# A change to a kernel

A Trainium2 kernel in Tile for eight cores. Each change is traced through the code before it is run; then its result is given, and at the end why.

## The inputs

From the reference program:

~~~python
kernel_name = 'mk_flamingo_gated_d1_seqx_r4_173103'
~~~

The reference program's inputs, by name, type and shape, before any split over the cores:

~~~text
x: bfloat16 [32, 112, 256]
ctx_1024: bfloat16 [32, 375, 256]
g_xattn: bfloat16 [1]
g_ffn: bfloat16 [1]
L0_xattn_Wq: bfloat16 [64, 256]
L0_xattn_bq: bfloat16 [64]
L0_xattn_Wk: bfloat16 [64, 256]
L0_xattn_bk: bfloat16 [64]
L0_xattn_Wv: bfloat16 [256, 256]
L0_xattn_bv: bfloat16 [256]
L0_ffn_Wr: bfloat16 [256, 8]
L0_ffn_norm_w: bfloat16 [8, 256]
L0_ffn_Wg: bfloat16 [8, 256, 512]
L0_ffn_Wu: bfloat16 [8, 256, 512]
L0_ffn_Wd: bfloat16 [8, 512, 256]
L0_ffn_f_norm: bfloat16 [256]
L0_ffn_fWg: bfloat16 [256, 128]
L0_ffn_fWu: bfloat16 [256, 128]
L0_ffn_fWd: bfloat16 [128, 256]
~~~

## The kernel

This version passes the check below.

~~~python
from concourse import mybir
import concourse.bass as bass
from concourse.replica_groups import get_cc_xor_peer_info
import ml_dtypes
import numpy as np
ACT = mybir.ActivationFunctionType
OP = mybir.AluOpType
AX = mybir.AxisListType
F32 = mybir.dt.float32
BF = mybir.dt.bfloat16
I32 = mybir.dt.int32
NB, S, D, SK, E, F = 4, 112, 256, 375, 8, 512
T = NB * S
KJ, KP = 3, 125
CAP = 1024.0
SLOTS = 16
LAG = 3
GROUPS = [list(range(8))]
def input_shard_spec():
    ax = ("core_a", "core_b", "hbm")
    return {"x": (ax, None, None), "ctx_1024": (ax, None, None)}
def _consts():
    b = np.zeros((128, 128 + 112 + 32 + 3 + 32 + 64), np.float32)
    b[:, :128] = np.eye(128)
    b[:112, 128:240] = np.triu(np.ones((112, 112)), 1)
    b[:32, 240:272] = np.tril(np.ones((32, 32)), -1)
    i = np.arange(32)
    b[:32, 272:275] = np.stack([i % 8, i // 8, i + 1], 1)
    b[:, 275:307] = 31 - np.arange(32)
    b[:, 307:371] = (np.arange(8)[None, :] < np.arange(8)[:, None]).astype(np.float32).reshape(-1)
    return b.astype(ml_dtypes.bfloat16)
def kernel(tc, ins, outs):
    nc = tc.nc
    out = outs[0]
    pid = nc.gpsimd.partition_id()
    v, a, g, t, sy = nc.vector, nc.scalar, nc.gpsimd, nc.tensor, nc.sync
    cb_np = _consts()
    cb_d = nc.inline_tensor(cb_np, name="cbf")
    with tc.sbuf_pool(name="c", bufs=1) as cp, tc.sbuf_pool(name="w", bufs=2) as wp, tc.psum_pool(
        name="ps", bufs=1
    ) as pp:
        def psA(shape, dt=F32):
            return pp.tile(shape, dt, tag="A", bufs=2, name="psA")
        def psB(shape, dt=F32):
            return pp.tile(shape, dt, tag="B", bufs=2, name="psB")
        def psT(shape, dt=BF):
            return pp.tile(shape, dt, tag="T", bufs=2, name="pT")
        def psTf(shape):
            return psT(shape, F32)
        xs = cp.tile([S, NB, D], BF, name="xs")
        cb = cp.tile([128, cb_np.shape[1]], BF, name="cb")
        ctx = cp.tile([KP, NB, KJ, D], BF, name="ctx")
        wqk = cp.tile([64, 2, D], BF, name="wqk")
        bqk = cp.tile([64, 2], BF, name="bqk")
        wv = cp.tile([128, 2, D], BF, name="wv")
        bvb = cp.tile([KP, D], BF, name="bvb")
        gg = cp.tile([128, 2], BF, name="gg")
        wr = cp.tile([128, 2, E], BF, name="wr")
        nw9 = cp.tile([9, D], BF, name="nw9")
        fg = cp.tile([128, 2, 128], BF, name="fg")
        fu = cp.tile([128, 2, 128], BF, name="fu")
        fd = cp.tile([128, D], BF, name="fd")
        def load_ctx(b):
            sy.dma_start(out=ctx[:, b], in_=ins["ctx_1024"][b].rearrange("(p j) d -> p j d", j=KJ))
        sy.dma_start(out=xs[:], in_=ins["x"][:].rearrange("b s d -> s b d"))
        a.dma_start(out=cb[:], in_=cb_d[:, :])
        load_ctx(0)
        a.dma_start(out=wqk[:, 1, :], in_=ins["L0_xattn_Wk"][:, :])
        sy.dma_start(out=wqk[:, 0, :], in_=ins["L0_xattn_Wq"][:, :])
        load_ctx(1)
        g.dma_start(out=gg[:, 0:1], in_=ins["g_xattn"][:].partition_broadcast(128))
        g.dma_start(out=bqk[:, 1:2], in_=ins["L0_xattn_bk"][:].unsqueeze(1))
        g.dma_start(out=bqk[:, 0:1], in_=ins["L0_xattn_bq"][:].unsqueeze(1))
        load_ctx(2)
        load_ctx(3)
        g.dma_start(out=gg[:, 1:2], in_=ins["g_ffn"][:].partition_broadcast(128))
        wgu = cp.tile([128, E, 2048], BF, name="wgu")
        wd = cp.tile([128, E, 1024], BF, name="wd")
        wgu5 = wgu[:].rearrange("p e (k g f) -> p e k g f", k=2, g=2)
        sides = [
            lambda: sy.dma_start(out=wv[:], in_=ins["L0_xattn_Wv"][:].rearrange("(k p) d -> p k d", p=128)),
            lambda: sy.dma_start(out=bvb[:], in_=ins["L0_xattn_bv"][:].partition_broadcast(KP)),
            lambda: sy.dma_start(out=nw9[0:8, :], in_=ins["L0_ffn_norm_w"][:, :]),
            lambda: sy.dma_start(out=nw9[8:9, :], in_=ins["L0_ffn_f_norm"][:].unsqueeze(0)),
            lambda: sy.dma_start(out=wr[:], in_=ins["L0_ffn_Wr"][:].rearrange("(p k) e -> p k e", k=2)),
            lambda: sy.dma_start(out=fg[:], in_=ins["L0_ffn_fWg"][:].rearrange("(p k) f -> p k f", k=2)),
            lambda: sy.dma_start(out=fu[:], in_=ins["L0_ffn_fWu"][:].rearrange("(p k) f -> p k f", k=2)),
            lambda: sy.dma_start(out=fd[:], in_=ins["L0_ffn_fWd"][:, :]),
        ]
        for e in range(E):
            for gu, w in ((0, "Wg"), (1, "Wu")):
                if sides:
                    sides.pop(0)()
                sy.dma_start(out=wgu5[:, e, :, gu, :], in_=ins[f"L0_ffn_{w}"][e].rearrange("(p k) f -> p k f", k=2))
        for e in range(E):
            sy.dma_start(out=wd[:, e].rearrange("p (f d) -> p f d", f=4), in_=ins["L0_ffn_Wd"][e].rearrange("(k p) f -> p k f", p=128))
        ident = cb[:, 0:128]
        lt = cb[:S, 128:240]
        lt32 = cb[:32, 240:272]
        desc = cb[:32, 272:275]
        iota = cb[:32, 275:307]
        rlt = cb[:S, 307:371].rearrange("p (a b) -> p a b", a=8)
        ones = cp.tile([S, 128], BF, name="ones")
        pw = cp.tile([S, 2], F32, name="pw")
        ev = cp.tile([S, 2, 2], F32, name="ev")
        y = pp.tile([S, NB, D], F32, name="y")
        yflat = y[:].rearrange("p b d -> p (b d)")
        dm = cp.tile([128, 384], BF, name="dm")
        v.memset(dm[:], 0.0)
        v.memset(ones[:], 1.0)
        v.memset(pw[:], -0.5)
        for i, c in enumerate((1.0, 1.0 + 1e-6, 1e-5, 1e-11)):
            v.memset(ev[:, i // 2, i % 2 : i % 2 + 1], c)
        hot = cp.tile([1, 1], F32, name="hot")
        a.activation(hot[:], dm[0:1, 0:1], ACT.Sigmoid)
        def warm(n, src):
            w = src.shape[1]
            for _ in range(n):
                t.matmul(y[:, 0, 0:w], lhsT=dm[:, 0:S], rhs=src, start=True, stop=True, skip_group_check=True)
        def zero(q):
            t.matmul(yflat[:, q * 512 : (q + 1) * 512], lhsT=dm[:, 0:S], rhs=dm[:, 0:1].to_broadcast([128, 512]), start=True, stop=False, skip_group_check=True)
        def pad():
            t.matmul(y[:, 1, 0:256], lhsT=dm[:, 0:S], rhs=dm[:, 128:384], start=False, stop=False, skip_group_check=True)
        warm(16, dm[:, 128:384])
        with tc.manual_schedule(engines={mybir.EngineType.PE, mybir.EngineType.Activation, mybir.EngineType.DVE, mybir.EngineType.Pool}):
            st = cp.tile([S, NB, 6], F32, name="st")
            mv = cp.tile([S, NB, 2], F32, name="mv")
            rs = cp.tile([S, NB], F32, name="rs")
            xn = cp.tile([S, NB, D], BF, name="xn")
            wqkT = cp.tile([128, 2, 2, 64], BF, name="wqkT")
            ctxT = cp.tile([128, NB, 2, SK], BF, name="ctxT")
            kT = cp.tile([64, NB, SK], BF, name="kT")
            bqf = cp.tile([64, 2], F32, name="bqf")
            xnT = cp.tile([128, 2, T], BF, name="xnT")
            qT = cp.tile([64, T], BF, name="qT")
            tg = cp.tile([128, 2], F32, name="tg")
            wvT = cp.tile([128, 2, D], BF, name="wvT")
            nwT = cp.tile([128, 2, 9], F32, name="nwT")
            sg = cp.tile([KP, NB, KJ, S], BF, name="sg")
            sgs = cp.tile([KP, NB, S], BF, name="sgs")
            uT = cp.tile([128, NB, 2, S], BF, name="uT")
            x1 = cp.tile([S, NB, D], F32, name="x1")
            st2 = cp.tile([S, NB, 6], F32, name="st2")
            mv2 = cp.tile([S, NB, 2], F32, name="mv2")
            sc = cp.tile([S, NB, 2], F32, name="sc")
            h = cp.tile([S, NB, D], BF, name="h")
            hT = cp.tile([128, 2, NB, S], BF, name="hT")
            hf = cp.tile([128, 2, NB, S], BF, name="hf")
            L = cp.tile([S, NB, E], F32, name="L")
            ir = cp.tile([S, NB], F32, name="ir")
            hb = cp.tile([S, NB], F32, name="hb")
            m8 = cp.tile([S, NB, 8], F32, name="m8")
            def ctx_t(b, ps, copy):
                pt = ps([128, 2, KJ, 126], BF)
                for k in range(2):
                    for j in range(KJ):
                        t.transpose(pt[:, k, j, 0:KP], ctx[:, b, j, k * 128 : (k + 1) * 128], ident[:KP, :KP])
                copy(ctxT[:, b].rearrange("p k (j c) -> p k j c", j=KJ), pt[:, :, :, 0:KP])
            def kproj(b, ps, e=None):
                pk = ps([64, SK])
                for k in range(2):
                    t.matmul(pk[:], lhsT=wqkT[:, 1, k, :], rhs=ctxT[:, b, k, :], start=k == 0, stop=k == 1)
                if e is v:
                    v.tensor_scalar(kT[:, b, :], pk[:], bqf[:, 1:2], None, OP.add)
                else:
                    a.activation(kT[:, b, :], pk[:], ACT.Identity, bias=bqf[:, 1:2])
            for q in (0, 2):
                for b in (q, q + 1):
                    v.bn_stats(st[:, b], xs[:, b])
                for b in (q, q + 1):
                    v.bn_aggr(mv[:, b], st[:, b])
                v.tensor_scalar(rs[:, q : q + 2], mv[:, q : q + 2, 1], 1e-5, None, OP.add)
                g.tensor_tensor(rs[:, q : q + 2], rs[:, q : q + 2], pw[:], OP.pow)
                if q == 0:
                    g.tensor_copy(bqf[:], bqk[:])
            def xn_norm(q):
                for b in (q, q + 1):
                    v.tensor_scalar(xn[:, b], xs[:, b], mv[:, b, 0:1], rs[:, b : b + 1], OP.subtract, OP.mult)
            def xn_t(q, ps, copy):
                pt = ps([128, 2, 2 * S], BF)
                for b in range(2):
                    for k in range(2):
                        t.transpose(pt[:, k, b * S : (b + 1) * S], xn[:, q + b, k * 128 : (k + 1) * 128], ident[:S, :S])
                copy(xnT[:, :, q * S : (q + 2) * S], pt[:])
            def qproj(q, ps):
                pq = ps([64, 2 * S])
                r = slice(q * S, (q + 2) * S)
                for k in range(2):
                    t.matmul(pq[:], lhsT=wqkT[:, 0, k, :], rhs=xnT[:, k, r], start=k == 0, stop=k == 1)
                if q:
                    a.activation(qT[:, r], pq[:], ACT.Identity, bias=bqf[:, 0:1])
                else:
                    v.tensor_scalar(qT[:, r], pq[:], bqf[:, 0:1], None, OP.add)
            def scores(b):
                pz = (psA if b % 2 else psB)([KP, KJ, S])
                for j in range(KJ):
                    t.matmul(pz[:, j, :], lhsT=kT[:, b, j * KP : (j + 1) * KP], rhs=qT[:, b * S : (b + 1) * S], start=True, stop=True, skip_group_check=True)
                a.activation(sg[:, b], pz[:], ACT.Sigmoid, scale=0.125)
                g.tensor_tensor(sgs[:, b], sg[:, b, 0], sg[:, b, 1], OP.add)
                g.tensor_tensor(sgs[:, b], sgs[:, b], sg[:, b, 2], OP.add)
            ctx_t(0, psB, a.copy)
            pt = psT([128, 2, 2, 64])
            for i in (1, 0):
                for k in range(2):
                    t.transpose(pt[:, i, k, :], wqk[:, i, k * 128 : (k + 1) * 128], ident[:64, :64])
            v.tensor_copy(wqkT[:], pt[:])
            xn_norm(0)
            warm(2, dm[:, 128:384])
            ctx_t(1, psA, v.tensor_copy)
            xn_t(0, psB, v.tensor_copy)
            xn_norm(2)
            kproj(0, psTf)
            ctx_t(2, psA, v.tensor_copy)
            qproj(0, psB)
            xn_t(2, psT, a.copy)
            ctx_t(3, psT, v.tensor_copy)
            scores(0)
            a.activation(tg[:], gg[:], ACT.Tanh)
            g.tensor_scalar(bvb[:], bvb[:], tg[:KP, 0:1], None, OP.mult)
            kproj(1, psA)
            qproj(2, psTf)
            kproj(2, psTf, v)
            scores(1)
            px = []
            def attend(b):
                pu = psT([128, 2, S], F32)
                for k in range(2):
                    for j in range(KJ):
                        t.matmul(pu[:, k, :], lhsT=ctx[:, b, j, k * 128 : (k + 1) * 128], rhs=sg[:, b, j, :], start=(k == 0 and j == 0), stop=j == KJ - 1, skip_group_check=True)
                if b < 2:
                    v.tensor_scalar(uT[:, b], pu[:], tg[:, 0:1], None, OP.mult)
                else:
                    a.activation(uT[:, b], pu[:], ACT.Copy, scale=tg[:, 0:1])
            def project(b):
                p = (psA if b % 2 else psB)([S, D])
                px.append(p)
                t.matmul(p[:], lhsT=ident[:S, :S], rhs=xs[:, b], start=True, stop=False)
                t.matmul(p[:], lhsT=sgs[:, b], rhs=bvb[:], start=False, stop=False)
                for k in range(2):
                    t.matmul(p[:], lhsT=uT[:, b, k, :], rhs=wvT[:, k, :], start=False, stop=k == 1)
            def stats(b):
                v.bn_stats(st2[:, b], px[b][:])
                v.bn_aggr(mv2[:, b], st2[:, b])
                v.scalar_tensor_tensor(sc[:, b], ev[:, 0], mv2[:, b, 1:2], ev[:, 1], OP.mult, OP.add)
                g.tensor_tensor(sc[:, b], sc[:, b], pw[:], OP.pow)
            def norm(b):
                if b < 2:
                    v.scalar_tensor_tensor(hb[:, b : b + 1], mv2[:, b, 0:1], -1.0, sc[:, b, 1:2], OP.mult, OP.mult)
                    a.activation(h[:, b], px[b][:], ACT.Identity, scale=sc[:, b, 1:2], bias=hb[:, b : b + 1])
                else:
                    v.tensor_scalar(h[:, b], px[b][:], mv2[:, b, 0:1], sc[:, b, 1:2], OP.subtract, OP.mult)
            def turn(lo, hi, copy):
                p = psT([128, 2, hi - lo, S])
                for b in range(lo, hi):
                    if b > lo:
                        zero(0)
                        zero(1)
                    for k in range(2):
                        t.transpose(p[:, k, b - lo, :], h[:, b].rearrange("p (d k) -> p k d", k=2)[:, k], ident[:S, :S])
                copy(hT[:, :, lo:hi], p[:])
            kproj(3, psA, v)
            scores(2)
            attend(0)
            pt = psT([128, 2, D])
            for k in range(2):
                for o in range(2):
                    t.transpose(pt[:, k, o * 128 : (o + 1) * 128], wv[:, o, k * 128 : (k + 1) * 128], ident[:])
            v.tensor_copy(wvT[:], pt[:])
            scores(3)
            attend(1)
            project(0)
            attend(2)
            project(1)
            stats(0)
            attend(3)
            project(2)
            stats(1)
            project(3)
            norm(0)
            stats(2)
            norm(1)
            stats(3)
            zero(0)
            pt = psT([128, 2, 10])
            for k in range(2):
                t.transpose(pt[:, k, 0:9], nw9[:].rearrange("p (d k) -> p k d", k=2)[:, k], ident[:9, :9])
            v.tensor_copy(nwT[:], pt[:, :, 0:9])
            norm(2)
            turn(0, 2, a.copy)
            zero(0)
            zero(1)
            a.copy(x1[:, 0], px[0][:])
            a.copy(x1[:, 1], px[1][:])
            norm(3)
            def fall_h(q):
                for k in range(2):
                    v.tensor_scalar(hf[:, k, q : q + 2], hT[:, k, q : q + 2], nwT[:, k, 8:9], None, OP.mult)
            fall_h(0)
            turn(2, 3, a.copy)
            v.reciprocal(ir[:], sc[:, :, 1])
            v.tensor_tensor(ir[:], sc[:, :, 0], ir[:], OP.mult)
            zero(0)
            zero(1)
            a.copy(x1[:, 2], px[2][:])
            a.copy(x1[:, 3], px[3][:])
            pfg = psA([128, T])
            pfu = psB([128, T])
            def fall_gu(i):
                for k in range(2):
                    t.matmul((pfg, pfu)[i][:], lhsT=(fg, fu)[i][:, k, :], rhs=hf[:, k].rearrange("p b s -> p (b s)"), start=k == 0, stop=k == 1)
            pl = psT([S, NB, E], F32)
            turn(3, 4, v.tensor_copy)
            for b in range(NB):
                if b == NB - 1:
                    zero(0)
                for k in range(2):
                    t.matmul(pl[:, b], lhsT=hT[:, k, b, :], rhs=wr[:, k, :], start=k == 0, stop=k == 1, skip_group_check=True)
            fall_h(2)
            pad()
            fall_gu(0)
            fall_gu(1)
            v.tensor_tensor(L[:], pl[:], ir[:].unsqueeze(2).to_broadcast([S, NB, E]), OP.mult)
            for b in range(NB):
                v.max(m8[:, b], L[:, b])
            mask = cp.tile([S, NB, E], BF, name="mask")
            dl = cp.tile([S, NB, E], F32, name="dl")
            s1 = cp.tile([S, NB, E], F32, name="s1")
            s2 = cp.tile([S, NB, E], F32, name="s2")
            sm = cp.tile([S, NB], F32, name="sm")
            wz = cp.tile([S, 33], F32, name="wz")
            wt = wz[:, 1:33].rearrange("p (b e) -> p b e", b=NB)
            ws = cp.tile([S, NB], F32, name="ws")
            fl = cp.tile([32, 2], F32, name="fl")
            flb = cp.tile([32, 1], BF, name="flb")
            oh = cp.tile([32, 32], BF, name="oh")
            mine = cp.tile([128, E], F32, name="mine")
            every = cp.tile([128, 8, E], F32, name="every")
            loc = cp.tile([S, NB, E], F32, name="loc")
            par = cp.tile([1, 32, 3], I32, name="par")
            cnt = cp.tile([1, 1], I32, name="cnt")
            why = "the list holds only constants of desc, and zeros"
            def load_v(s):
                _, (er, br, wc) = nc.values_load_multi_w_load_instructions(s, engines=[mybir.EngineType.DVE], min_val=0, max_val=32, skip_runtime_bounds_check_because=why)
                er = nc.s_assert_within(er, 0, E - 1, skip_runtime_bounds_check_because=why)
                br = nc.s_assert_within(br, 0, NB - 1, skip_runtime_bounds_check_because=why)
                return er, br, wc
            def load_t(s):
                _, (ep, bp) = nc.values_load_multi_w_load_instructions(s, engines=[mybir.EngineType.PE], min_val=0, max_val=7, skip_runtime_bounds_check_because=why)
                return ep, nc.s_assert_within(bp, 0, NB - 1, skip_runtime_bounds_check_because=why)
            v.tensor_tensor(mask[:], L[:], m8[:, :, 1:2].to_broadcast([S, NB, E]), OP.is_ge)
            v.tensor_tensor(dl[:], L[:], m8[:, :, 0:1].to_broadcast([S, NB, E]), OP.subtract)
            a.activation(s1[:], dl[:], ACT.Sigmoid)
            a.activation(s2[:], dl[:], ACT.Sigmoid, scale=-1.0)
            pc = psT([32, 1], F32)
            t.matmul(pc[:], lhsT=mask[:].rearrange("p b e -> p (b e)"), rhs=ones[:, 0:1], start=True, stop=True)
            ptt = psT([128, E], F32)
            for b in range(NB):
                t.matmul(ptt[:], lhsT=ones[:], rhs=mask[:, b, :], start=b == 0, stop=b == NB - 1)
            v.tensor_scalar(flb[:], pc[:], 0.5, None, OP.is_ge)
            v.tensor_copy(fl[:, 0:1], flb[:])
            pad()
            pc = psT([32, 1], F32)
            t.matmul(pc[:], lhsT=lt32, rhs=flb[:], start=True, stop=True)
            v.tensor_copy(mine[:], ptt[:])
            v.tensor_copy(fl[:, 1:2], pc[:])
            v.tensor_scalar(oh[:], iota, fl[:, 1:2], fl[:, 0:1], OP.is_equal, OP.mult)
            pcn = psB([S, NB, E])
            t.matmul(pcn[:].rearrange("p b e -> p (b e)"), lhsT=lt, rhs=mask[:].rearrange("p b e -> p (b e)"), start=True, stop=False, skip_group_check=True)
            for b in range(NB - 1):
                n = NB - 1 - b
                t.matmul(pcn[:, b + 1 :, :], lhsT=ones[:, :S], rhs=mask[:, b : b + 1, :].to_broadcast([S, n, E]), start=False, stop=b == NB - 2, skip_group_check=True)
            with tc.collective(replica_groups=GROUPS, shared_outs=[every[:]], sems=1, stream="cnt") as cc:
                inc = cc.remote_dma_broadcast_einops(every[:], mine[:], remote_sem=cc.sems[0], repeat="R p f -> S p R f")
                cc.wait_inc(cc.sems[0], inc, acquire=[every[:]])
            a.copy(loc[:], pcn[:])
            zero(1)
            pc = psT([1, 4, 32], F32)
            for q in range(3):
                t.matmul(pc[:, q, :], lhsT=desc[:, q : q + 1], rhs=oh[:], start=True, stop=True, skip_group_check=True)
            t.matmul(pc[:, 3, 0:1], lhsT=flb[:], rhs=ones[:32, 0:1], start=True, stop=True, skip_group_check=True)
            v.tensor_copy(par[:].rearrange("p s q -> p q s"), pc[:, 0:3, :])
            pad()
            pad()
            def load_four(e):
                four = par[0:1, 32 - SLOTS : 36 - SLOTS, 0:3].rearrange("p s q -> p (s q)")
                _, r = nc.values_load_multi_w_load_instructions(four, engines=[e], min_val=0, max_val=32, skip_runtime_bounds_check_because=why)
                return [(nc.s_assert_within(r[q], 0, E - 1, skip_runtime_bounds_check_because=why), nc.s_assert_within(r[q + 1], 0, NB - 1, skip_runtime_bounds_check_because=why), r[q + 2]) for q in (0, 3, 6, 9)]
            first_t = load_four(mybir.EngineType.PE)
            first = load_four(mybir.EngineType.DVE)
            t.matmul(yflat[:, 0:32], lhsT=dm[:, 0:S], rhs=wgu[:, :, 0:2048:512], start=True, stop=False, skip_group_check=True)
            live = {}
            def scale(u):
                er, br, wc = first[u] if u < 4 else load_v(par[0:1, 32 - SLOTS + u, 0:3])
                hs = wp.tile([128, 2, S], BF, name="hs", bufs=3)
                scaled(er, br, hs)
                live[u] = wc, hs
            def scaled(er, br, hs):
                for k in range(2):
                    i = v.tensor_scalar(hs[:, k, :], hT[:, k, bass.ds(br, 1), :].rearrange("p b s -> p (b s)"), nwT[:, k, bass.ds(er, 1)], None, OP.mult)
                return i
            scale(0)
            scale(1)
            v.reciprocal(s2[:], s2[:])
            v.tensor_tensor(s1[:], s1[:], s2[:], OP.mult)
            v.tensor_copy(cnt[:], pc[:, 3, 0:1])
            v.memset(wz[:, 0:1], 0.0)
            v.tensor_reduce(sm[:], s1[:], AX.X, OP.add)
            v.tensor_tensor(s1[:], s1[:], mask[:], OP.mult)
            v.reciprocal(sm[:], sm[:])
            v.tensor_tensor(wt, s1[:], sm[:].unsqueeze(2).to_broadcast([S, NB, E]), OP.mult)
            v.tensor_reduce(ws[:], wt, AX.X, OP.add)
            def prepare(b):
                g.tensor_scalar(pre[:, b], x1[:, b], cA[:, b : b + 1], cB[:, b : b + 1], OP.mult, OP.add)
                g.tensor_scalar(fb[:, b], fb[:, b], ko[:, b : b + 1], None, OP.mult)
                g.tensor_tensor(pre[:, b], fb[:, b], pre[:, b], OP.add)
            def finish(b):
                v.scalar_tensor_tensor(ot[:S, b], y[:, b], kg[:, b : b + 1], pre[:, b], OP.mult, OP.add)
                for arm in tc.SwitchCoreId([mybir.EngineType.Pool], n=128):
                    r = arm.logical % 8
                    if r:
                        to = get_cc_xor_peer_info(arm.logical, r)
                        cc.remote_dma(all_o[b][:, r], ot[:, b], remote_sem=cc.sems[b], pid=to.peer_pid, routing_id=to.peer_routing_id, dma_engine_mask=to.peer_dma_mask)
                    else:
                        if b == 0:
                            cc.wait_entry_barrier(synchronizes=[])
                        total = sum(get_cc_xor_peer_info(arm.logical ^ q, q).peer_dma_mask.bit_count() for q in range(1, 8))
                        cc.wait_inc(cc.sems[b], total, acquire=[all_o[b][:]])
                sy.dma_start(out=out[b], in_=ot[:S, b])
                sy.dma_start(out=out[:, :, :].rearrange("(r b) s d -> b s r d", b=NB)[b, :, 1:8], in_=all_o[b][:S, 1:8])
            gf = cp.tile([128, T], BF, name="gf")
            uf = cp.tile([128, T], BF, name="uf")
            af = cp.tile([128, NB, S], BF, name="af")
            a.activation(gf[:], pfg[:], ACT.Gelu)
            a.copy(uf[:], pfu[:])
            g.tensor_tensor(af[:].rearrange("p b s -> p (b s)"), gf[:], uf[:], OP.mult)
            pre = cp.tile([S, NB, D], F32, name="pre")
            ot = cp.tile([128, NB, D], BF, name="ot")
            g.memset(ot[96:128], 0.0)
            all_o = [cp.tile([128, 8, D], BF, name=f"all_o{b}") for b in range(NB)]
            for b in range(NB):
                for r in range(1, 8):
                    g.memset(all_o[b][:, r], 0.0)
            ko = cp.tile([S, NB], F32, name="ko")
            kg = cp.tile([S, NB], F32, name="kg")
            cA = cp.tile([S, NB], F32, name="cA")
            cB = cp.tile([S, NB], F32, name="cB")
            def coefficients():
                rl = cp.tile([S, 8], F32, name="rl")
                g.tensor_copy(rl[:].unsqueeze(1), rlt[:, bass.ds(pid, 1), :])
                bs = cp.tile([S, E, 8], F32, name="bs")
                g.tensor_tensor(bs[:], every[:S].rearrange("p r e -> p e r"), rl[:].unsqueeze(1).to_broadcast([S, E, 8]), OP.mult)
                for n in (4, 2, 1):
                    g.tensor_tensor(bs[:, :, 0:n], bs[:, :, 0:n], bs[:, :, n : 2 * n], OP.add)
                g.tensor_tensor(loc[:], loc[:], bs[:, :, 0].unsqueeze(1).to_broadcast([S, NB, E]), OP.add)
                g.tensor_scalar(loc[:], loc[:], CAP, None, OP.is_ge)
                g.tensor_tensor(loc[:], loc[:], mask[:], OP.mult)
                for n in (4, 2, 1):
                    g.tensor_tensor(loc[:, :, 0:n], loc[:, :, 0:n], loc[:, :, n : 2 * n], OP.add)
                g.tensor_scalar(ko[:], loc[:, :, 0], 0.5, tg[:S, 1:2], OP.is_ge, OP.mult)
                g.tensor_scalar(kg[:], ko[:], tg[:S, 1:2], -1.0, OP.subtract, OP.mult)
                g.tensor_tensor(cA[:], kg[:], ws[:], OP.mult)
                g.tensor_scalar(cA[:], cA[:], tg[:S, 1:2], None, OP.add)
                g.tensor_tensor(cA[:], cA[:], sc[:, :, 0], OP.mult)
                g.tensor_tensor(cB[:], cA[:], mv2[:, :, 0], OP.mult)
                g.tensor_scalar(cB[:], cB[:], -1.0, None, OP.mult)
                g.tensor_scalar(cA[:], cA[:], 1.0, None, OP.add)
            fb = cp.tile([S, NB, D], BF, name="fb")
            def fall_down(q):
                pf = psT([S, 2, D], F32)
                for b in (q, q + 1):
                    t.matmul(pf[:, b - q], lhsT=af[:, b, :], rhs=fd[:], start=True, stop=True, skip_group_check=True)
                a.copy(fb[:, q : q + 2], pf[:])
                for b in (q, q + 1):
                    prepare(b)
            def more():
                nblk = nc.values_load(cnt[0:1, 0:1], min_val=0, max_val=32, skip_runtime_bounds_check_because=why)
                x = tc.alloc_semaphore("more")
                pg, pu, pt = psA([S, F]), psB([S, F]), psT([128, 4, S])
                hs, gt, at, aT = (wp.tile(sh, BF, name=n + "m", bufs=1) for n, sh in (("hs", [128, 2, S]), ("gt", [S, F]), ("at", [S, 4, 128]), ("aT", [128, 4, S])))
                ends = (mybir.EngineType.PE, mybir.EngineType.Activation, mybir.EngineType.DVE)
                with tc.If(nblk > SLOTS):
                    with tc.tile_critical(name="more"):
                        with nc.Fori(SLOTS, nblk, engines=ends) as i:
                            i = nc.s_assert_within(i, SLOTS, 31, skip_runtime_bounds_check_because=why)
                            c = (i - SLOTS) * 6
                            er, br, wc = load_v(par[0:1, bass.ds(31 - i, 1), 0:3])
                            ep, bp = load_t(par[0:1, bass.ds(31 - i, 1), 0:2])
                            v.wait_ge(x, c)
                            scaled(er, br, hs).then_inc(x, 1)
                            t.wait_ge(x, c + 1)
                            for gu, dst in ((0, pg), (1, pu)):
                                for k in range(2):
                                    mm = t.matmul(dst[:], lhsT=hs[:, k, :], rhs=wgu[:, bass.ds(ep, 1), (k * 2 + gu) * F : (k * 2 + gu + 1) * F], start=k == 0, stop=k == 1)
                            mm.then_inc(x, 1)
                            a.wait_ge(x, c + 2)
                            a.activation(gt[:], pg[:], ACT.Gelu).then_inc(x, 1)
                            v.wait_ge(x, c + 3)
                            v.scalar_tensor_tensor(at[:].rearrange("p f c -> p (f c)"), gt[:], wz[:, bass.ds(wc, 1)], pu[:], OP.mult, OP.mult).then_inc(x, 1)
                            t.wait_ge(x, c + 4)
                            for f in range(4):
                                mm = t.transpose(pt[:, f, :], at[:, f, :], ident[:S, :S])
                            mm.then_inc(x, 1)
                            a.wait_ge(x, c + 5)
                            a.copy(aT[:], pt[:]).then_inc(x, 1)
                            t.wait_ge(x, c + 6)
                            for f in range(4):
                                t.matmul(y[:, bass.ds(bp, 1), :], lhsT=aT[:, f, :], rhs=wd[:, bass.ds(ep, 1), f * D : (f + 1) * D], start=False, stop=False, skip_group_check=True)
            def blocks():
                ends = [SLOTS - 7, SLOTS - 5, SLOTS - 3]
                done = [0]
                def downs(s):
                    for _ in range(2):
                        if LAG <= s and done[0] <= s - 2:
                            ep, bp, aT = live[done[0]]
                            for f in range(4):
                                t.matmul(y[:, bass.ds(bp, 1), :], lhsT=aT[:, f, :], rhs=wd[:, bass.ds(ep, 1), f * D : (f + 1) * D], start=False, stop=False, skip_group_check=True)
                            if done[0] in ends[:2]:
                                finish(ends.index(done[0]))
                            done[0] += 1
                def turns(s):
                    if 0 <= s - 1 < SLOTS:
                        ep, bp, at = live[s - 1]
                        pt = psT([128, 4, S])
                        aT = wp.tile([128, 4, S], BF, name="aT", bufs=LAG + 2)
                        n = 1 if s < SLOTS else 2
                        for i in range(n):
                            if i:
                                pt = psT([128, 4, S])
                            c = slice(i * 4 // n, (i + 1) * 4 // n)
                            for f in range(4)[c]:
                                t.transpose(pt[:, f, :], at[:, f, :], ident[:S, :S])
                            a.copy(aT[:, c], pt[:, c])
                        live[s - 1] = ep, bp, aT
                    downs(s)
                following = first_t[0][:2]
                for s in range(SLOTS + 2):
                    if 1 < s + 1 < SLOTS:
                        scale(s + 1)
                    if s < SLOTS:
                        wc, hs = live[s]
                        ep, bp = following
                        pg = psA([S, F])
                        pu = psB([S, F])
                        for gu, dst in ((0, pg), (1, pu)):
                            for k in range(2):
                                t.matmul(dst[:], lhsT=hs[:, k, :], rhs=wgu[:, bass.ds(ep, 1), (k * 2 + gu) * F : (k * 2 + gu + 1) * F], start=k == 0, stop=k == 1)
                        if s < 3:
                            following = first_t[s + 1][:2]
                        elif s + 1 < SLOTS:
                            following = load_t(par[0:1, 33 - SLOTS + s, 0:2])
                        gt = wp.tile([S, F], BF, name="gt", bufs=3)
                        at = wp.tile([S, 4, 128], BF, name="at", bufs=3)
                        n = 1 if s < SLOTS - 1 else 2
                        for i in range(n):
                            c = slice(i * F // n, (i + 1) * F // n)
                            a.activation(gt[:, c], pg[:, c], ACT.Gelu)
                            v.scalar_tensor_tensor(at[:].rearrange("p f c -> p (f c)")[:, c], gt[:, c], wz[:, bass.ds(wc, 1)], pu[:, c], OP.mult, OP.mult)
                        live[s] = ep, bp, at
                    turns(s)
                    if s == SLOTS - 1:
                        finish(NB - 2)
                    if s in (4, 5):
                        fall_down(2 * s - 8)
                    if s == 6:
                        more()
            coefficients()
            with tc.collective(replica_groups=GROUPS, shared_outs=[o[:] for o in all_o], sems=NB, stream="out") as cc:
                blocks()
                finish(NB - 1)
~~~

## The check

Each version is built for the chip and then run in the instruction-level simulator with its race detector on. The run must end, and the outputs must be finite and agree with the reference within bounds. A version can fail by a data race, a semaphore race, a deadlock, NaN or inf, wrong values, a read of memory that it has not written, or a refusal by the build. The simulator fills memory that was never written with NaN and refuses most reads of bytes that still belong to an earlier tile. Tile gives a tile its slot at its first write; tiles of one tag take their slots in the order in which the code first writes them, while other ready work may be reordered; a deadlock over slots is found when the kernel is built.

## Change 1, to the kernel above

~~~diff
--- before.py
+++ after.py
@@ -13,7 +13,7 @@
 T = NB * S
 KJ, KP = 3, 125
 CAP = 1024.0
-SLOTS = 16
+SLOTS = 8
 LAG = 3
 GROUPS = [list(range(8))]
 def input_shard_spec():
@@ -386,6 +386,7 @@
                 _, r = nc.values_load_multi_w_load_instructions(four, engines=[e], min_val=0, max_val=32, skip_runtime_bounds_check_because=why)
                 return [(nc.s_assert_within(r[q], 0, E - 1, skip_runtime_bounds_check_because=why), nc.s_assert_within(r[q + 1], 0, NB - 1, skip_runtime_bounds_check_because=why), r[q + 2]) for q in (0, 3, 6, 9)]
             first_t = load_four(mybir.EngineType.PE)
+            v.reciprocal(s2[:], s2[:])
             first = load_four(mybir.EngineType.DVE)
             t.matmul(yflat[:, 0:32], lhsT=dm[:, 0:S], rhs=wgu[:, :, 0:2048:512], start=True, stop=False, skip_group_check=True)
             live = {}
@@ -400,7 +401,6 @@
                 return i
             scale(0)
             scale(1)
-            v.reciprocal(s2[:], s2[:])
             v.tensor_tensor(s1[:], s1[:], s2[:], OP.mult)
             v.tensor_copy(cnt[:], pc[:, 3, 0:1])
             v.memset(wz[:, 0:1], 0.0)
@@ -559,9 +559,9 @@
                     turns(s)
                     if s == SLOTS - 1:
                         finish(NB - 2)
-                    if s in (4, 5):
-                        fall_down(2 * s - 8)
-                    if s == 6:
+                    if s in (1, 2):
+                        fall_down(2 * s - 2)
+                    if s == 0:
                         more()
             coefficients()
             with tc.collective(replica_groups=GROUPS, shared_outs=[o[:] for o in all_o], sems=NB, stream="out") as cc:
~~~

### Trace

1. The diff in order.
 - `SLOTS` goes 16 to 8. It sets `par` indices, the `Fori` start, `c`, `ends`, the trip count of `blocks`, and the two-way splits near the end.
 - `v.reciprocal(s2[:], s2[:])` moves up, between the PE and DVE `load_four` calls.
 - `fall_down` moves to s = 1, 2 with argument `2 * s - 2`; `more()` moves from s = 6 to s = 0. These touch tags A, B and T, `y`, `fb`, `pre`, and `cnt`.

2. Which list places hold blocks? `lt32` is strictly lower, so `pc[m]` counts flagged entries after m. `iota` is 31 - s, so the last flagged pair sits at place 31 and earlier pairs sit below it, in ascending batch order. `load_four` reads `par[0:1, 24:28]`. For u = 4..7, `load_v` reads 28..31. `load_t` reads `33 - 8 + s`, giving 28 at s = 3 and 31 at s = 6; at s = 7 no load is made. `more` reads `31 - i` for i = 8 upward: 23 down to 0. Every place is covered once, in bounds.

3. Does each `finish` follow its batch's last block? `ends` is [1, 3, 5]. Top-2 routing gives every batch at least two flagged experts, so batches 1 to 3 hold at least six places at the end. Batch 0 thus ends at or before index 1, batch 1 by 3, batch 2 by 5. `downs` starts at s = 3 and does blocks 0 and 1, then `finish(0)`. s = 4 does 2; s = 5 does 3, then `finish(1)`; s = 6 does 4; s = 7 does 5, and then `finish(NB - 2)` follows `turns(7)`. s = 8 and 9 do 6 and 7, before `finish(3)`. All four hold for any routing, including exactly 8 blocks.

4. Are the overflow blocks in `y` before `finish(0)`? `more()` is emitted at s = 0, the first finish at s = 3. `cnt` is written by `v.tensor_copy(cnt[:], pc[:, 3, 0:1])` before `blocks`, and `wz` is filled by the memset and the `wt` multiply there too.

5. Does an earlier `more` disturb PSUM bits in `y`? Bank 1 was zeroed by `zero(1)` with its bits set. For bank 0 the `yflat[:, 0:32]` matmul has `start=True`: the Trainium skill's PSUM page says this clears the whole bank's bits. The first `start=False` write to each other column therefore overwrites, and later ones add. The first writer may now be the loop or block 0; the sum is the same. Each batch has blocks, so all columns get written.

6. The loop's semaphore: i = 8 has c = 0, with waits 0 to 6 and six increments: DVE, PE, ACT, DVE, PE, ACT. i = 9 has c = 6. i = 31 has c = 138 and ends at 144. `v.wait_ge(x, c)` opens only after the previous `a.copy(aT...)`. The next `aT` write waits for c + 5, behind later PE increments; the skill's TensorE page states matmuls complete in program order, so the previous down matmuls have read `aT`. A longer trip count changes nothing in the chain.

7. Could slots lock? At s = 0, tag A goes `pfg`, `pg`, then the loop's `pg`. `pfg` is freed by the `gf` activation, emitted before `blocks`. Tag B has `pfu` and `pcn`, freed by `uf` and `loc` copies. Tag T's last `pc` is freed by the `cnt` copy. At s = 1, T takes the turn's `pt` and then `pf`. No reader sits behind its own slot's waiter.

8. `fall_down(0)` at s = 1 and `fall_down(2)` at s = 2 cover batches 0 to 3. `af` is produced by Pool before `coefficients()`; `prepare` follows `coefficients` on Pool. `pre[:, 0]` exists before `finish(0)` at s = 3. Pool reaches its part of the `If` after `coefficients`, whose inputs need no later PE work.

9. The moved reciprocal: `s2` comes from the earlier sigmoid and is next read by `s1 * s2`, still later on DVE. Nothing between touches it.

10. Registers: at `more`, `first` entries 2 and 3 and `first_t` entries 1 to 3 are still live, alongside the loop's values. That is about eight on PE against about six before. The register limit is not in the printed lines.

11. The riskiest new access is the loop's accumulation into `y` ahead of the main blocks; it closes on the `start=True` matmul and the later finishes. The remaining doubt is register room and loop trips not exercised before. The forecast is a pass.

Verdict before the run: it passes the check (chance of passing: 79 in 100).

### Result

The version passed the check.

## Why change 1 passed

A near version read memory that it had not written, or went out of bounds:

~~~text
concourse.bass_interp.WorkerFailure: Worker process crashed during simulation: 1 (exit code 1), 2 (exit code 1), 3 (exit code 1), 4 (exit code 1), 5 (exit code 1), 6 (exit code 1), 7 (exit code 1), 8 (exit code 1)
Worker 1 raised RuntimeError: Attempt to read data for sbuf tensor pre_609 (id: 73) accessed memory that's uninitialized
(The other workers' errors are in this exception's `raised`, and on stderr.)
~~~

From that version to this one:

~~~diff
--- before.py
+++ after.py
@@ -560,6 +560,6 @@
                     if s == SLOTS - 1:
                         finish(NB - 2)
-                    if s in (4, 5):
-                        fall_down(2 * s - 8)
+                    if s in (1, 2):
+                        fall_down(2 * s - 2)
                     if s == 0:
                         more()
~~~

The place most easily broken is `pre`. `finish(b)` reads `pre[:, b]`, and `prepare(b)`, called by `fall_down`, writes it. By the code, `SLOTS = 8` makes `ends` [1, 3, 5]. `downs` starts at s = 3, does blocks 0 and 1, and there emits `finish(0)`. `fall_down(2 * s - 2)` at s in (1, 2) writes `pre` for batches 0 and 1 at s = 1 and for 2 and 3 at s = 2, so every writer is traced before its reader and Tile orders the pair.

The near version kept `fall_down(2 * s - 8)` at s in (4, 5). There `finish(0)` comes inside `turns(3)`, one step before `fall_down(0)`. The message names the tensor, `pre_609`, but not the batch; `pre[:, 0]` is likely the read, since batch 1 is prepared at s = 4 and first read at s = 5. The rule is that Tile orders conflicting accesses as traced: a read traced ahead of every write is not ordered behind any of them, and here it finds bytes never written.

In the passing kernel with 16 slots, block 9 is done at s = 11, so s = 4 and 5 were early enough.

On a chip. No chip run of this version is shown, and a pass in the simulator leaves that open.

The trace in hindsight. Step 8 decided it: "`pre[:, 0]` exists before `finish(0)` at s = 3", with step 3 giving the trip of each finish. Step 10 is false in "about eight on PE against about six before". At s = 0 blocks 0 to 3 all have a pair pending, block 0's included for its down matmuls: eight values, plus the loop's two, makes ten besides the loop's index and bound. Before, at s = 6, blocks 5, 6 and 7 gave six plus two, so eight. The step said the register limit is not printed; the pass settles that doubt for the build. Whether the simulated inputs ran the overflow loop, and how many trips, is not shown.

To carry over. When a change to a slot count moves the trip at which a consumer such as `finish` is emitted, recompute that trip and check that each buffer's producer, here `fall_down` through `prepare`, is emitted earlier.
